# A change to a kernel

A Trainium2 kernel in raw Bass. Each change is traced through the code before it is run; then its result is given, and at the end why.

## The kernel

This version passes the check below. Parts that the changes do not touch are left out, as marked.

~~~python
from contextlib import ExitStack
import concourse.bass as bass
from concourse import mybir
F32 = mybir.dt.float32
BF16 = mybir.dt.bfloat16
I32 = mybir.dt.int32
U32 = mybir.dt.uint32
ALU = mybir.AluOpType
ACT = mybir.ActivationFunctionType
AX = mybir.AxisListType.X
P = 128
LN_EPS = 1e-5
# ... lines 13 to 18 left out
GROUPS = [[0], [1, 2], [3, 4], [5, 6], [7]]
class Lane:
    def __init__(self, sem):
        self.sem, self.count, self.ops, self.seen, self.last = sem, 0, [], {}, None
    def wait(self, *tokens):
        for sem, value in tokens:
            if self.seen.get(sem.name, 0) < value:
                self.seen[sem.name] = value
                self.ops.append(lambda e, s=sem, v=value: e.wait_ge(s, v))
    def do(self, instruction, *after):
        self.wait(*after)
        self.count += 1
        self.ops.append(lambda e: instruction(e).then_inc(self.sem, 1))
        self.last = (self.sem, self.count)
        return self.last
    def then(self, instruction, *after):
        return self.do(instruction, self.last, *after)
    def quiet(self, instruction):
        self.ops.append(instruction)
    def dma(self, transfer, gate, *after):
        self.wait(*after)
        gate.count += 16
        self.ops.append(lambda e: transfer(e).then_inc(gate.sem, 16))
        return (gate.sem, gate.count)
class Gate:
    def __init__(self, sem):
        self.sem, self.count = sem, 0
# ... lines 46 to 53 stand in the diff
        return tokens
class Ring:
# ... lines 56 to 64 stand in the diff
def build(nc, a):
    B, S, D = a["x"].shape
    T = a["fside"].shape[2]
    E, _, I = a["WgT"].shape
    DC, IC, ST = D // P, I // P, S // P
    BT = B * T
    SCALE = float(D) ** -0.5
    EW = 2 * DC * I + IC * D
    GT = [len(g) * ST for g in GROUPS]
    RT = [2 * n + E - 1 for n in GT]
    NTM, RTM = max(GT), max(RT)
    assert sum(GROUPS, []) == list(range(B)) and D == 2 * P and T == 64 and S == 512 and I == 512
    ctx = ExitStack()
    with ctx:
        def sb(name, shape, dt=F32):
            return ctx.enter_context(nc.sbuf_tensor(name, shape, dt))
        def sem(name):
            return ctx.enter_context(nc.semaphore(name))
        def gate(name):
            return Gate(sem(name))
        expert_w = sb("expert_w", [P, E, EW])
        shared_w = sb("shared_w", [P, EW])
# ... lines 87 to 93 stand in the diff
        actT = Slot(sb("actT", [P, I]))
        rows_in = Ring([Slot(sb(f"rows_in{i}", [P, D]), gate(f"s_rows_in{i}")) for i in range(2)])
        rowsT = Ring([Slot(sb(f"rowsT{i}", [P, D])) for i in range(2)])
        rows_out = Ring([Slot(sb(f"rows_out{i}", [P, D]), gate(f"s_rows_out{i}")) for i in range(2)])
        picked = Ring([Slot(sb(f"picked{i}", [P, D]), gate(f"s_picked{i}")) for i in range(3)])
        score = Slot(sb("score", [P, ST, T]), gate("s_score"))
# ... lines 100 to 103 left out
        values = sb("values", [P, B // 2, D])
# ... lines 105 to 117 left out
        before = sb("before", [P, P])
# ... lines 119 to 128 left out
                      t=sb(f"ln_{k}_t", [P, ST])) for k in ("att", "moe0", "moe1", "mix0", "mix1", "lin")}
        sm = {k: sb(f"sm_{k}", [P, ST]) for k in ("amax", "asum", "rmax", "rsum", "ws", "bs", "A", "B", "t")}
        prob = sb("prob", [P, NTM, E])
        prob2 = sb("prob2", [P, NTM, E])
        hot = [sb(f"hot{k}", [P, NTM, E]) for k in range(2)]
        chosen = sb("chosen", [P, NTM + 1, E])
        posn = sb("posn", [P, NTM + 1, E])
        rt = sb("rt", [P, NTM, E])
        rt2 = sb("rt2", [P, E, E])
        rs = {k: sb(f"rs_{k}", [P, n]) for k, n in
              dict(best=NTM, tiles=E, base=E, pos=NTM, cum=E, eid=RTM).items()}
        cmp_id = sb("cmp_id", [P, RTM, E])
        slot_of = [[sb(f"slot_of{g}{k}", [P, NTM], U32) for k in range(2)] for g in range(2)]
# ... lines 142 to 151 stand in the diff
        at = [0]
        def temp(n, dt=F32):
            v = tail[:, at[0]:at[0] + n]
            at[0] += n
            return v.bitcast(dt) if dt is not F32 else v
        ctxT = temp(DC * BT).rearrange("p (c n) -> p c n", c=DC)
        wk, wv, wq, ws = (temp(DC * D).rearrange("p (c n) -> p c n", c=DC) for _ in range(4))
# ... lines 159 to 161 left out
        tern_i = temp(DC * D, I32).rearrange("p (c n) -> p c n", c=DC)
# ... lines 163 to 171 left out
        GX, GF, BR, ASC, BCW, BCB = 0, 2, 4, 7, 8, 9
# ... lines 173 to 202 left out
        V.wait(gates_ok)
        GX0, GX1, GF0, GF1 = (scal[:, k:k + 1] for k in (GX, GX + 1, GF, GF + 1))
# ... lines 205 to 217 left out
        def bank_for(pe=PE):
            b = misc.next()
            PE.wait(*b.take())
# ... lines 221 to 233 left out
        PE.wait(ctx_in, small_in, ident_ok, ones_ok, prep_ok)
# ... lines 235 to 237 left out
        PE.wait(V.last)
# ... lines 239 to 245 left out
        def late_prologue():
# ... lines 247 to 260 left out
            PE.wait(late_in)
# ... lines 262 to 268 left out
        def norm_stats(k, x, ok, first=0):
            s, st = ln[k], {}
# ... lines 271 to 274 left out
            def aggregate():
                V.wait(V.last)
                for i in range(ST):
                    V.do(lambda e, i=i: e.bn_aggr(s["mv"][:, first + i, :], s["stats"][:, i, :]))
            def power():
                c = V.then(lambda e: e.tensor_scalar(var, s["mv"][:, first:first + ST, 1], LN_EPS, None, ALU.add))
                st["r"] = G.do(lambda e: e.tensor_tensor(r, var, halves[:, :], ALU.pow), c)
            def newton():
                V.do(lambda e: e.tensor_tensor(t, r, r, ALU.mult), st["r"])
                V.then(lambda e: e.tensor_tensor(t, t, var, ALU.mult))
                V.then(lambda e: e.tensor_scalar(t, t, -0.5, 1.5, ALU.mult, ALU.add))
                ok[0] = V.then(lambda e: e.tensor_tensor(r, r, t, ALU.mult))
            return [stats, aggregate, power, newton]
        def normalize(k, x, i, at, stats_ok):
            s, slot = ln[k], normed.next()
            slot.ready = V.do(lambda e: e.tensor_scalar(slot.ap[:, :], x[:, i, :], s["mv"][:, at, 0:1], s["r"][:, at:at + 1],
                                                        ALU.subtract, ALU.mult), stats_ok, *slot.take())
            slot.free = []
# ... lines 293 to 299 stand in the diff
                    b = bank_for()
                    for n, slot in enumerate(slots):
                        PE.wait(slot.ready)
                        for c in range(DC):
# ... lines 304 to 310 stand in the diff
                    box[:] = [V.last]
# ... lines 312 to 318 stand in the diff
            first = GROUPS[gi].index(b) * ST
            key = f"moe{gi % 2}"
            half = (b % 2) * T
            stats1, stats2, lnT1, lnT2 = [None], [None], [], []
            def load():
                x = xs[b] = stream.next()
                x.ready = SP.dma(lambda e: e.dma_start(x.ap[:, :, :], a["x"][b].rearrange("(i p) d -> p i d", p=P)),
                                 x.gate, *x.take())
                st["side"] = SP.dma(lambda e: e.dma_start(score.ap[:, :, :], a["fside"][b].rearrange("(i p) d -> p i d", p=P)),
                                    score.gate, *score.take())
            def arrived():
                V.wait(xs[b].ready)
                V.do(lambda e: e.tensor_scalar(score.ap[:, :, :], score.ap[:, :, :], side_w, None, ALU.mult), st["side"])
            def scores():
                bk = bank_for()
                PE.wait(*lnT1, *attn_ready)
                for i in range(ST):
# ... lines 336 to 345 stand in the diff
            def softmax():
                sc, m = score.ap, sm["amax"]
                V.then(lambda e: e.tensor_reduce(m[:, :], sc[:, :, :], AX, ALU.max))
# ... lines 349 to 355 stand in the diff
                V.then(lambda e: e.reciprocal(sm["asum"][:, :], sm["asum"][:, :]))
                st["sum"] = V.then(lambda e: e.tensor_scalar(sm["asum"][:, :], sm["asum"][:, :], GX0, None, ALU.mult))
            def turn():
                bk, w = bank_for(), st["w"]
                PE.wait(st["e"])
                for i in range(ST):
                    f = lambda e, i=i: e.transpose(bk.ap[:, i * P:(i + 1) * P], w.ap[:, i * P:(i + 1) * P], ident[:, :])
                    done = PE.do(f) if i == ST - 1 else PE.quiet(f)
                st["eT"] = A.do(lambda e: e.activation(w.ap[:, 512:1024], bk.ap[:, :], ACT.Copy), done)
                bk.free = [st["eT"]]
            def weigh(h):
                def step():
                    bk, w, x = bank_for(), st["w"], xs[b].ap
                    PE.wait(st["eT"])
                    for n in range(2):
                        i = 2 * h + n
                        f = lambda e, i=i, n=n: e.matmul(bk.ap[:, n * D:(n + 1) * D], w.ap[half:half + T, 512 + i * P:512 + (i + 1) * P],
                                                         values[half:half + T, b // 2, :], start=True, stop=True)
                        done = PE.do(f) if n else PE.quiet(f)
                    if h == 1:
                        w.free = [done]
                    for n in range(2):
                        i = 2 * h + n
                        V.do(lambda e, i=i, n=n: e.scalar_tensor_tensor(
                            out=x[:, i, :], in0=bk.ap[:, n * D:(n + 1) * D], scalar=sm["asum"][:, i:i + 1], in1=x[:, i, :],
                            op0=ALU.mult, op1=ALU.add), done, st["sum"])
                    bk.free = [V.last]
# ... lines 383 to 392 stand in the diff
                    PE.quiet(lambda e, o=o: e.matmul(o, ones[0:1, :], row_rb[0:1, :], start=True, stop=False))
                    for c in range(DC):
# ... lines 395 to 401 stand in the diff
                st["p"] = A.last
            def sigmoid():
                pr = prob[:, first:first + ST, :]
# ... lines 405 to 413 stand in the diff
            pr, p2, ch, rb = prob[:, 0:n, :], prob2[:, 0:n, :], chosen[:, 0:n, :], rt[:, 0:n, :]
            best = rs["best"][:, 0:n]
            def wide_(v):
                return v.unsqueeze(2).to_broadcast([P, n, E])
            def choose(k):
                rank = rank8[:, :].unsqueeze(1).to_broadcast([P, n, E])
                def step():
                    src, top, h = (pr, p2)[k], share[par][k][:, 0:n], hot[k][:, 0:n, :]
                    V.then(lambda e, s=src, t=top: e.tensor_reduce(t, s, AX, ALU.max))
                    V.then(lambda e, s=src, t=top: e.tensor_tensor(rb, s, wide_(t), ALU.is_equal))
                    V.then(lambda e: e.tensor_tensor(rb, rb, rank, ALU.mult))
                    V.then(lambda e: e.tensor_reduce(best, rb, AX, ALU.max))
                    V.then(lambda e, h=h: e.tensor_tensor(h, rank, wide_(best), ALU.is_equal))
                    if k == 0:
                        V.then(lambda e, h=h: e.scalar_tensor_tensor(out=p2, in0=h, scalar=-2.0, in1=pr, op0=ALU.mult, op1=ALU.add))
                return step
            def choice():
# ... lines 431 to 435 left out
            def count():
                bk = bank_for()
                PE.wait(V.last, consts_ok)
# ... lines 439 to 446 left out
            def place():
                total = posn[:, n, :]
                t2 = rt2[:, :, :]
                tiles, base, cum = (rs[k][:, :] for k in ("tiles", "base", "cum"))
# ... lines 451 to 457 left out
            def place_rows():
                pos, base = posn[:, 0:n, :], rs["base"][:, :]
                V.then(lambda e: e.tensor_tensor(pos, pos, base.unsqueeze(1).to_broadcast([P, n, E]), ALU.add))
                for k in range(2):
                    V.then(lambda e, k=k: e.tensor_tensor(rb, hot[k][:, 0:n, :], pos, ALU.mult))
                    V.then(lambda e: e.tensor_reduce(rs["pos"][:, 0:n], rb, AX, ALU.add))
                    V.then(lambda e, k=k: e.tensor_copy(slot_of[par][k][:, 0:n], rs["pos"][:, 0:n]), *gathers_done[par])
            def place_owners():
                cum = rs["cum"][:, :]
                cm = cmp_id[:, 0:R, :]
                V.then(lambda e: e.tensor_tensor(cm, cum.unsqueeze(1).to_broadcast([P, R, E]),
                                                 tile_id[:, 0:R].unsqueeze(2).to_broadcast([P, R, E]), ALU.is_le))
# ... lines 470 to 556 stand in the diff
            bg, bu = w["banks"]
            h = w["act"] = act.next()
            t = A.do(lambda e: e.activation(h.ap[:, :], bg.ap[:, :], ACT.Tanh, scale=0.5), w["gate_ok"], *h.take())
            V.do(lambda e: e.scalar_tensor_tensor(out=h.ap[:, :], in0=h.ap[:, :], scalar=1.0, in1=bg.ap[:, :],
                                                  op0=ALU.add, op1=ALU.mult), t)
            w["h"] = V.then(lambda e: e.scalar_tensor_tensor(out=h.ap[:, :], in0=h.ap[:, :], scalar=0.5, in1=bu.ap[:, :],
# ... lines 563 to 568 stand in the diff
            for c in range(IC):
# ... lines 570 to 639 stand in the diff
            stats, lnT = [None], mixT[b]
            waiting = []
            def gather(i, k):
                def step():
                    y = picked.next()
                    y.ready = G.dma(lambda e: e.indirect_dma_start(
                        out=y.ap[:, :], out_offset=None, in_=outs_dram[par][0:RT[gi] * P, :],
                        in_offset=bass.IndirectOffsetOnAxis(ap=slot_of[par][k][:, first + i:first + i + 1], axis=0)),
                        y.gate, *stored[gi].values(), *y.take())
                    waiting.append((i, k, y))
                return step
            def add():
                i, k, y = waiting.pop(0)
# ... lines 653 to 657 left out
            ahead = len(picked.slots)
            steps = order[:ahead]
            for g in order[ahead:]:
                steps += [add, g]
            steps += [add] * ahead + [lambda: V.wait(V.last)]
# ... lines 663 to 669 left out
        def feature(b, ec):
            def step():
                bk = bank_for()
                PE.wait(*mixT[b])
                for c in range(DC):
                    f = lambda e, c=c: e.matmul(bk.ap[:, :], feat_w[:, c, ec * P:(ec + 1) * P], out_work.ap[:, c * S:(c + 1) * S],
                                                start=c == 0, stop=c == DC - 1)
                    done = PE.do(f) if c == DC - 1 else PE.quiet(f)
                if ec == DC - 1:
                    out_work.free = [done]
                feat_ok[b, ec] = V.do(lambda e: e.tensor_copy(featT[ec].ap[:, :], bk.ap[:, :]), done, *feat_read[ec])
                bk.free = [feat_ok[b, ec]]
# ... lines 682 to 685 left out
        def sum_unit(u):
            b, ec, m, w, ready = u
            PE.wait(ready)
            if (ec, m) == (0, 0):
                PE.wait(*rho_bank.take())
# ... lines 691 to 697 left out
        def tanh_steps(b, ec):
            def unit(m):
                def step():
# ... lines 701 to 703 left out
                    for n in range(2):
                        t = b * T + 2 * m + n
                        z, f, c = w.ap[:, n * S:(n + 1) * S], featT[ec].ap[:, :], txtT[:, ec, t:t + 1]
                        if on_scalar:
                            ready = A.do(lambda e, z=z, f=f, c=c: e.activation(z, f, ACT.Tanh, bias=c), feat_ok[b, ec], *free)
# ... lines 709 to 712 left out
                    else:
                        ready = A.do(lambda e: e.activation(w.ap[:, :], w.ap[:, :], ACT.Tanh), V.last)
# ... lines 715 to 718 left out
            steps = [unit(m) for m in range(T // 2)]
# ... lines 720 to 725 left out
        def mix_out(b):
            st = {}
# ... lines 728 to 732 left out
            def turn():
                w, bk = st["w"], bank_for()
                PE.wait(st["ev"])
# ... lines 736 to 753 left out
            def weigh_with(out, vec):
                def step():
                    cv = vec[:, b * T:(b + 1) * T].unsqueeze(1).to_broadcast([P, ST, T])
                    V.then(lambda e: e.tensor_tensor(rho[:, :, :], rho_e[:, :, :], cv, ALU.mult))
                    V.then(lambda e: e.tensor_reduce(sm[out][:, :], rho[:, :, :], AX, ALU.add))
                    V.then(lambda e: e.tensor_tensor(sm[out][:, :], sm[out][:, :], sm["rsum"][:, :], ALU.mult))
# ... lines 760 to 772 left out
            def apply_to_x():
                V.wait(V.last)
                for i in range(ST):
                    V.do(lambda e, i=i: e.tensor_scalar(x.ap[:, i, :], x.ap[:, i, :], sm["A"][:, i:i + 1], sm["B"][:, i:i + 1],
                                                        ALU.mult, ALU.add))
                V.wait(V.last)
            def quantize(i):
                def step():
                    s, o = normalize("lin", x.ap, i, i, stats4[0]), normed.next()
                    q = out_work.ap[:, S:2 * S].bitcast(BF16)[:, i * D:(i + 1) * D]
                    V.then(lambda e: e.tensor_scalar(o.ap[:, :], s.ap[:, :], inv_step, 0.0, ALU.mult, ALU.max), *o.take())
                    V.do(lambda e: e.tensor_scalar(s.ap[:, :], s.ap[:, :], inv_step, 0.0, ALU.mult, ALU.min))
                    V.then(lambda e: e.tensor_tensor(s.ap[:, :], s.ap[:, :], o.ap[:, :], ALU.add))
                    V.then(lambda e: e.tensor_scalar(s.ap[:, :], s.ap[:, :], QMAX, -QMAX, ALU.min, ALU.max))
                    V.then(lambda e: e.tensor_scalar(q, s.ap[:, :], ROUND, ROUND, ALU.add, ALU.subtract), *(out_work.take() if i == 0 else []))
                    s.free, o.free = [], []
                return step
            def turn_quant():
                w, bk = out_work, bank_for()
                pb, q = bk.ap[:, :].bitcast(BF16), w.ap[:, S:2 * S].bitcast(BF16)
                PE.wait(V.last)
                for n in range(ST * DC):
                    f = lambda e, n=n: e.transpose(pb[:, n * P:(n + 1) * P], q[:, n * P:(n + 1) * P], identb[:, :])
                    done = PE.do(f) if n == ST * DC - 1 else PE.quiet(f)
                st["qT"] = V.do(lambda e: e.tensor_copy(w.ap[:, 0:S].bitcast(BF16), pb), done)
                bk.free = [st["qT"]]
            def linear(h):
                def step():
                    w, bk = out_work, bank_for()
                    qT = w.ap[:, 0:S].bitcast(BF16)
                    PE.wait(st["qT"])
# ... lines 804 to 817 left out
                    if h == 1:
                        slot = xs[b]
# ... lines 820 to 825 left out
        def mix(gi):
            g = GROUPS[gi]
            steps = mix_in(g[0]) + [feature(g[0], 0), feature(g[0], 1)]
            for n, b in enumerate(g):
                out = unfinished[:]
                steps += out[:1] + merge(tanh_steps(b, 0), out[1:])
                a1 = tanh_steps(b, 1)
                flush = a1.pop()
                more = []
                if n + 1 < len(g):
                    a1 = merge(a1, mix_in(g[n + 1]) + [feature(g[n + 1], 0)])
                    more = [feature(g[n + 1], 1)]
                steps += a1 + [flush] + more
                unfinished[:] = mix_out(b)
            return steps
        late_prologue()
        temps_read = [PE.last, V.last]
        experts_in = [None]
        def load_weights():
            load_expert(shared_w[:, :], a["WgsT"], a["WusT"], a["WdsT"])
            zero_rows(rows_dram[0])
            for k in range(E):
                load_expert(expert_w[:, k, :], a["WgT"][k], a["WuT"][k], a["WdT"][k], *(temps_read if k >= E - 2 else []))
            zero_rows(rows_dram[1])
            experts_in[0] = g_exp.token()
# ... lines 851 to 874 stand in the diff
        block = ctx.enter_context(nc.Block())
        for name, lane in (("sync", SP), ("gpsimd", G), ("scalar", A), ("vector", V), ("tensor", PE)):
            def body(e, lane=lane):
                for op in lane.ops:
                    op(e)
            {"sync": block.sync, "gpsimd": block.gpsimd, "scalar": block.scalar, "vector": block.vector,
             "tensor": block.tensor}[name](body)
class _Later:
    def __init__(self, xs, b):
        self.xs, self.b = xs, b
    @property
    def ap(self):
        return self.xs[self.b].ap
    def __getitem__(self, key):
        return self.xs[self.b].ap[key]
def kernel(**inputs):
# ... lines 891 to 894 left out
    B, T = i["ctx_1024"].shape[0], i["ctx_1024"].shape[1]
    D = i["x"].shape[2]
# ... lines 897 to 924 left out
~~~

## The check

Each version is built for the chip and then run in the instruction-level simulator with its race detector on. The run must end, and the outputs must be finite and agree with the reference within bounds. A version can fail by a data race, a semaphore race, a deadlock, NaN or inf, wrong values, a read of memory that it has not written, or a refusal by the build. The simulator fills memory that was never written with NaN and refuses most reads of bytes that still belong to an earlier tile. The race detector takes semaphore waits and drains, with what follows from them, as order. Queue order serves between TensorE's matmuls and transposes, except in the row-tile case below; on another engine it does not order a compute instruction's write after an earlier compute instruction's read, whatever the distance. It also counts as data races, when nothing orders them, two engines on one PSUM bank and 32-partition quadrant, reads included; two matmuls from different row tiles of one tiling mode into one bank and quadrant; and two Pool instructions in which different Q7 cores both read or both write the same 16 partitions, the cores being counted from each operand's start partition. A wait on an engine's compute instruction covers its earlier compute instructions. Most reads of SBUF or PSUM bytes last written under another tensor's name are refused, padding included.

## Change 1, to the kernel above

~~~diff
--- before.py
+++ after.py
@@ -46,8 +46,8 @@
     def token(self):
         return (self.sem, self.count)
 class Slot:
-    def __init__(self, ap, gate=None):
-        self.ap, self.gate, self.free, self.ready = ap, gate, [], None
+    def __init__(self, ap, gate=None, pool_gate=None):
+        self.ap, self.gate, self.pool_gate, self.free, self.ready = ap, gate, pool_gate, [], None
     def take(self):
         assert self.free is not None, "taken before its last user gave it back"
         tokens, self.free = self.free, None
@@ -56,9 +56,12 @@
     def __init__(self, slots):
         self.slots, self.at = slots, -1
     def next(self):
-        self.at += 1
-        slot = self.slots[self.at % len(self.slots)]
-        return slot
+        for _ in self.slots:
+            self.at += 1
+            slot = self.slots[self.at % len(self.slots)]
+            if slot.free is not None:
+                return slot
+        assert False, "all slots are held"
 def merge(*lists):
     keyed = [((i + 0.5) / len(l), n, i, s) for n, l in enumerate(lists) for i, s in enumerate(l)]
     return [s for _, _, _, s in sorted(keyed, key=lambda k: k[:3])]
@@ -87,7 +90,7 @@
         stream = Ring([Slot(sb(f"x{i}", [P, ST, D]), gate(f"s_x{i}")) for i in range(6)])
         normT = Slot(sb("normT", [P, DC * S]))
         featT = [Slot(sb(f"featT{c}", [P, S])) for c in range(DC)]
-        normed = Ring([Slot(sb(f"normed{i}", [P, D]), gate(f"s_normed{i}")) for i in range(4)])
+        normed = Ring([Slot(sb(f"normed{i}", [P, D]), gate(f"s_normed{i}"), gate(f"s_scatter{i}")) for i in range(4)])
         wide = Ring([Slot(sb(f"wide{i}", [P, 1024])) for i in range(4)])
         attn_work, out_work = Slot(sb("attn_work", [P, 1024])), Slot(sb("out_work", [P, 1024]))
         act = Ring([Slot(sb(f"act{i}", [P, I])) for i in range(2)])
@@ -142,10 +145,11 @@
         share = [[sb(f"share{g}{k}", [P, NTM]) for k in range(2)] for g in range(2)]
         owner = [sb(f"owner{g}", [P, RTM], I32) for g in range(2)]
         banks = [Slot(ctx.enter_context(nc.psum_tensor(f"bank{i}", [P, 512], F32))) for i in range(8)]
-        up_banks = Ring([(banks[0], banks[1]), (banks[2], banks[3])])
+        up_banks = [(banks[0], banks[1]), (banks[2], banks[3])]
         actT_bank, row_bank, rho_bank = banks[4], banks[5], banks[6]
         misc = Ring([banks[7], banks[0], banks[1], banks[2], banks[3], banks[4], banks[5]])
         rows_dram = [nc.dram_tensor(f"rows_by_expert{g}", (RTM * P, D), F32, kind="Internal").ap() for g in range(2)]
+        norm_dram = nc.dram_tensor("norm_rows", (NTM, P, D), F32, kind="Internal").ap()
         outs_dram = [nc.dram_tensor(f"expert_rows{g}", (RTM * P, D), F32, kind="Internal").ap() for g in range(2)]
         V, A, PE, G, SP = (Lane(sem(n)) for n in ("s_vector", "s_scalar", "s_tensor", "s_gpsimd", "s_sync"))
         tail = expert_w[:, E - 2:E, :].rearrange("p e n -> p (e n)")
@@ -293,7 +297,7 @@
             return slot
         def chunks(slot):
             return slot.ap[:, :].rearrange("p (c n) -> p c n", c=DC)
-        def transpose_norm(k, x, first, stats_ok, box, target):
+        def transpose_norm(k, x, first, stats_ok, box, target, keep=None):
             def pair(h):
                 def step():
                     slots = [normalize(k, x, i, first + i, stats_ok[0]) for i in (2 * h, 2 * h + 1)]
@@ -304,7 +308,7 @@
                             f = lambda e, n=n, c=c, s=slot: e.transpose(b.ap[:, (n * DC + c) * P:(n * DC + c + 1) * P],
                                                                         s.ap[:, c * P:(c + 1) * P], ident[:, :])
                             done = PE.do(f) if c == DC - 1 else PE.quiet(f)
-                        slot.free = [done]
+                        slot.free = [done] + ([keep(2 * h + n, slot)] if keep else [])
                     out = chunks(target).rearrange("p c (i n) -> p i c n", n=P)[:, 2 * h:2 * h + 2, :, :]
                     b.free = [V.do(lambda e: e.tensor_copy(out, b.ap[:, :].rearrange("p (i c n) -> p i c n", i=2, c=DC)),
                                    done, *(target.take() if h == 0 else []))]
@@ -312,7 +316,8 @@
                 return step
             return [pair(0), pair(1)]
         xs = {}
-        moe_ok = {}
+        normT_ok = {}
+        kept, norm_read = {}, {}
         def attend(b):
             st = {}
             gi = next(i for i, g in enumerate(GROUPS) if b in g)
@@ -336,10 +341,10 @@
                     o = bk.ap[:, i * T:(i + 1) * T]
                     PE.quiet(lambda e, o=o: e.matmul(o, ones[0:1, :], row_qb[0:1, b * T:(b + 1) * T], start=True, stop=False))
                     for c in range(DC):
-                        f = lambda e, o=o, c=c, i=i: e.matmul(o, normT.ap[:, c * S + i * P:c * S + (i + 1) * P],
+                        f = lambda e, o=o, c=c, i=i: e.matmul(o, attn_work.ap[:, c * S + i * P:c * S + (i + 1) * P],
                                                               keysq[:, c, b * T:(b + 1) * T], start=False, stop=c == DC - 1)
                         done = PE.do(f) if c == DC - 1 and i == ST - 1 else PE.quiet(f)
-                normT.free = [done]
+                st["scored"] = done
                 sc = score.ap
                 bk.free = [V.do(lambda e: e.scalar_tensor_tensor(out=sc[:, :, :], in0=bk.ap[:, 0:ST * T].rearrange("p (i t) -> p i t", t=T),
                                                                  scalar=SCALE, in1=sc[:, :, :], op0=ALU.mult, op1=ALU.add), V.last, done)]
@@ -349,7 +354,7 @@
                 V.then(lambda e: e.tensor_tensor(sc[:, :, :], sc[:, :, :], m[:, :].unsqueeze(2).to_broadcast([P, ST, T]), ALU.subtract))
                 w = st["w"] = attn_work
                 ex = st["ex"] = w.ap[:, 0:ST * P].rearrange("p (i t) -> p i t", t=P)[:, :, half:half + T]
-                st["e"] = A.do(lambda e: e.activation(ex, sc[:, :, :], ACT.Exp), V.last, *w.take())
+                st["e"] = A.do(lambda e: e.activation(ex, sc[:, :, :], ACT.Exp), V.last, st["scored"])
                 score.free = [st["e"]]
             def sums():
                 V.do(lambda e: e.tensor_reduce(sm["asum"][:, :], st["ex"], AX, ALU.add), st["e"])
@@ -383,10 +388,14 @@
                 return step
             def attended():
                 V.wait(V.last)
-            def normed_moe():
-                moe_ok[b] = stats2[0]
+            def keep(i, slot):
+                tok = SP.dma(lambda e: e.dma_start(norm_dram[first + i], slot.ap[:, :]), slot.gate, slot.ready,
+                             *norm_read.get(first + i, []))
+                kept[first + i] = tok
+                return tok
             def logits():
                 bk = bank_for()
+                normT_ok[b] = lnT2
                 PE.wait(*lnT2)
                 for i in range(ST):
                     o = bk.ap[:, i * E:(i + 1) * E]
@@ -395,7 +404,6 @@
                         f = lambda e, o=o, c=c, i=i: e.matmul(o, normT.ap[:, c * S + i * P:c * S + (i + 1) * P], router_w[:, c, :],
                                                               start=False, stop=c == DC - 1)
                         done = PE.do(f) if c == DC - 1 and i == ST - 1 else PE.quiet(f)
-                normT.free = [done]
                 pr = prob[:, first:first + ST, :]
                 bk.free = [A.do(lambda e: e.activation(pr, bk.ap[:, 0:ST * E].rearrange("p (i n) -> p i n", n=E), ACT.Exp, scale=-1.0),
                                 done, *prob_free)]
@@ -405,9 +413,9 @@
                 V.do(lambda e: e.tensor_scalar(pr, pr, 1.0, None, ALU.add), st["p"])
                 V.then(lambda e: e.reciprocal(pr, pr))
             x = _Later(xs, b)
-            return ([load, arrived] + norm_stats("att", x, stats1) + transpose_norm("att", x, 0, stats1, lnT1, normT)
+            return ([load, arrived] + norm_stats("att", x, stats1) + transpose_norm("att", x, 0, stats1, lnT1, attn_work)
                     + [scores, softmax, sums, turn, weigh(0), weigh(1), attended] + norm_stats(key, x, stats2, first)
-                    + [normed_moe] + transpose_norm(key, x, first, stats2, lnT2, normT) + [logits, sigmoid])
+                    + transpose_norm(key, x, first, stats2, lnT2, normT, keep) + [logits, sigmoid])
         prob_free = []
         def route(gi):
             par, n, R, group = gi % 2, GT[gi], RT[gi], GROUPS[gi]
@@ -470,87 +478,104 @@
                 V.then(lambda e: e.tensor_reduce(rs["eid"][:, 0:R], cm, AX, ALU.add))
                 placed[gi] = V.then(lambda e: e.tensor_scalar(owner[par][:, 0:R], rs["eid"][:, 0:R], float(E - 1), None, ALU.min),
                                     *owner_free[par])
+            rows = {}
+            def reload(i):
+                def step():
+                    slot = rows[i] = normed.next()
+                    slot.ready = SP.dma(lambda e: e.dma_start(slot.ap[:, :], norm_dram[i]), slot.gate, kept[i], *slot.take())
+                    norm_read[i] = [slot.ready]
+                return step
             def scatter(i):
                 def step():
-                    b, key = group[i // ST], f"moe{par}"
-                    slot = normalize(key, xs[b].ap, i % ST, i, moe_ok[b])
+                    slot = rows[i]
                     for k in range(2):
                         tok = G.dma(lambda e, k=k: e.indirect_dma_start(
                             out=rows_dram[par], out_offset=bass.IndirectOffsetOnAxis(ap=slot_of[par][k][:, i:i + 1], axis=0),
-                            in_=slot.ap[:, :], in_offset=None), slot.gate, slot.ready, placed[gi], *rows_free[par],
+                            in_=slot.ap[:, :], in_offset=None), slot.pool_gate, slot.ready, placed[gi], *rows_free[par],
                             g_zero.token())
                     slot.free = [tok]
-                    scattered.setdefault(gi, {})[slot.gate.sem.name] = tok
+                    scattered.setdefault(gi, {})[slot.pool_gate.sem.name] = tok
                 return step
-            return [choose(0), choose(1), choice, count, place, place_rows, place_owners] + [scatter(i) for i in range(n)]
+            moves = [s for i in range(n + 2) for s in ([scatter(i - 2)] if i > 1 else []) + ([reload(i)] if i < n else [])]
+            return [choose(0), choose(1), choice, count, place, place_rows, place_owners] + moves
         placed, scattered = {}, {}
         gathers_done = [[], []]
         owner_free = [[], []]
         rows_free = [[], []]
-        tiles = [(gi, "shared", i) for gi in range(len(GROUPS)) for i in range(GT[gi])]
-        tiles = []
-        for gi in range(len(GROUPS)):
-            tiles += [(gi, "shared", i) for i in range(GT[gi])] + [(gi, "routed", s) for s in range(RT[gi])]
+        units = []
         work = {}
         stored = {}
+        HALF = S // 2
+        def shared_units(b):
+            return [("shared", b, h, k) for h in range(2) for k in range(2)]
+        def routed_units(gi):
+            return [("routed", gi, s, None) for s in range(RT[gi])]
+        def is_routed(n):
+            return n < len(units) and units[n][0] == "routed"
         def fetch(n):
-            if n >= len(tiles) or tiles[n][1] != "routed":
+            if not is_routed(n) or "rows" in work.get(n, {}):
                 return
-            gi, _, s = tiles[n]
+            _, gi, s, _ = units[n]
             r = work.setdefault(n, {})["rows"] = rows_in.next()
             r.ready = SP.dma(lambda e: e.dma_start(r.ap[:, :], rows_dram[gi % 2][s * P:(s + 1) * P, :]), r.gate,
                              *r.take(), *scattered[gi].values())
         def turn_rows(n):
-            if n >= len(tiles):
+            if not is_routed(n) or "rowsT" in work.get(n, {}):
                 return
-            gi, kind, s = tiles[n]
-            w = work.setdefault(n, {})
-            if kind == "routed":
-                r = w["rows"]
-                w["owner_ok"] = placed[gi]
-            else:
-                b = GROUPS[gi][s // ST]
-                r = normalize(f"moe{gi % 2}", xs[b].ap, s % ST, s, moe_ok[b])
+            fetch(n)
+            _, gi, s, _ = units[n]
+            w = work[n]
+            r = w["rows"]
             PE.wait(r.ready, *row_bank.take())
             for c in range(DC):
                 f = lambda e, c=c: e.transpose(row_bank.ap[:, c * P:(c + 1) * P], r.ap[:, c * P:(c + 1) * P], ident[:, :])
                 done = PE.do(f) if c == DC - 1 else PE.quiet(f)
-            r.free = [done]
-            if kind == "routed":
-                rows_free[gi % 2] = [done]
-            w["rows_ok"] = done
-        def copy_rows(n):
-            if n >= len(tiles):
-                return
-            w = work[n]
+            r.free = rows_free[gi % 2] = [done]
             t = w["lhsT"] = rowsT.next()
-            w["rowsT"] = V.do(lambda e: e.tensor_copy(t.ap[:, :], row_bank.ap[:, 0:D]), w["rows_ok"], *t.take())
+            w["rowsT"] = V.do(lambda e: e.tensor_copy(t.ap[:, :], row_bank.ap[:, 0:D]), done, *t.take())
             row_bank.free = [w["rowsT"]]
         N1 = DC * I
         def gate_products(n):
-            gi, kind, s = tiles[n]
-            w = work[n]
-            w["banks"] = up_banks.next()
-            PE.wait(w["rowsT"], experts_in[0])
+            kind, gi, s, _ = units[n]
+            w = work.setdefault(n, {})
+            w["banks"] = up_banks[n % 2]
+            PE.wait(experts_in[0])
             if kind == "routed":
-                PE.wait(w["owner_ok"])
+                PE.wait(w["rowsT"], placed[gi])
                 def load_owner(e):
                     w["e"] = e.value_load(owner[gi % 2][0:1, s:s + 1], min_val=0, max_val=E - 1)
                 PE.quiet(load_owner)
-            weights = expert_w[:, :, :].rearrange("p e n -> p (e n)")
-            w["rhs"] = lambda lo, m: (shared_w[:, lo:lo + m] if kind == "shared"
-                                      else weights[:, bass.ds(w["e"] * EW + lo, m)])
-            w["gate_ok"] = products(w, w["banks"][0], 0)
+            else:
+                PE.wait(*normT_ok[gi])
+            w["gate_ok"] = products(n, w["banks"][0], 0)
         def up_products(n):
+            kind, b, h, k = units[n]
             w = work[n]
-            w["up_ok"] = products(w, w["banks"][1], N1)
-            w["lhsT"].free = [w["up_ok"]]
-        def products(w, bank, lo):
+            w["up_ok"] = products(n, w["banks"][1], N1)
+            if kind == "routed":
+                w["lhsT"].free = [w["up_ok"]]
+            elif (h, k) == (1, 1):
+                normT.free = [w["up_ok"]]
+        def expert_rows(w, lo, n):
+            return expert_w[:, :, :].rearrange("p e n -> p (e n)")[:, bass.ds(w["e"] * EW + lo, n)]
+        def products(n, bank, lo):
+            kind, _, h, k = units[n]
+            w = work[n]
             PE.wait(*bank.take())
-            t = w["lhsT"].ap
-            for c in range(DC):
-                f = lambda e, c=c: e.matmul(bank.ap[:, :], t[:, c * P:(c + 1) * P], w["rhs"](lo + c * I, I), start=c == 0, stop=c == DC - 1)
-                done = PE.do(f) if c == DC - 1 else PE.quiet(f)
+            if kind == "routed":
+                t = w["lhsT"].ap
+                for c in range(DC):
+                    f = lambda e, c=c: e.matmul(bank.ap[:, :], t[:, c * P:(c + 1) * P], expert_rows(w, lo + c * I, I),
+                                                start=c == 0, stop=c == DC - 1)
+                    done = PE.do(f) if c == DC - 1 else PE.quiet(f)
+            else:
+                for j in range(2):
+                    for c in range(DC):
+                        at = lo + c * I + (2 * k + j) * P
+                        f = lambda e, c=c, j=j, at=at: e.matmul(bank.ap[:, j * HALF:(j + 1) * HALF], shared_w[:, at:at + P],
+                                                                normT.ap[:, c * S + h * HALF:c * S + (h + 1) * HALF],
+                                                                start=c == 0, stop=c == DC - 1)
+                        done = PE.do(f) if (j, c) == (1, DC - 1) else PE.quiet(f)
             return done
         def gate_act(n):
             w = work[n]
@@ -563,6 +588,8 @@
                                                              op0=ALU.mult, op1=ALU.mult), w["up_ok"])
             bg.free = bu.free = [w["h"]]
         def turn_act(n):
+            if not is_routed(n):
+                return
             w = work[n]
             h = w["act"]
             PE.wait(w["h"], *actT_bank.take())
@@ -570,70 +597,66 @@
                 f = lambda e, c=c: e.transpose(actT_bank.ap[:, c * P:(c + 1) * P], h.ap[:, c * P:(c + 1) * P], ident[:, :])
                 done = PE.do(f) if c == IC - 1 else PE.quiet(f)
             h.free = [done]
-            w["turned"] = done
-        def copy_act(n):
-            w = work[n]
-            w["actT"] = A.do(lambda e: e.activation(actT.ap[:, :], actT_bank.ap[:, :], ACT.Copy), w["turned"], *actT.take())
+            w["actT"] = A.do(lambda e: e.activation(actT.ap[:, :], actT_bank.ap[:, :], ACT.Copy), done, *actT.take())
             actT_bank.free = [w["actT"]]
         def narrow(n):
-            gi, kind, s = tiles[n]
-            w = work[n]
+            kind, gi, s, k = units[n]
+            w = work.pop(n)
+            if kind == "shared":
+                b, h, bank = gi, s, actT_bank
+                PE.wait(w["h"], *(bank.take() if k == 0 else []))
+                for i in range(2):
+                    for j in range(2):
+                        at = 2 * N1 + (2 * k + j) * D
+                        f = lambda e, i=i, j=j, at=at: e.matmul(bank.ap[:, i * D:(i + 1) * D],
+                                                                w["act"].ap[:, j * HALF + i * P:j * HALF + (i + 1) * P],
+                                                                shared_w[:, at:at + D], start=(k, i, j) == (0, 0, 0), stop=(k, i, j) == (1, 1, 1))
+                        done = PE.do(f) if (i, j) == (1, 1) else PE.quiet(f)
+                w["act"].free = [done]
+                if k == 1:
+                    x = xs[b].ap[:, 2 * h:2 * h + 2, :]
+                    bank.free = [V.do(lambda e: e.scalar_tensor_tensor(out=x, in0=bank.ap[:, :].rearrange("p (i d) -> p i d", d=D),
+                                                                       scalar=GF0, in1=x, op0=ALU.mult, op1=ALU.add), done)]
+                return
             PE.wait(w["actT"], *row_bank.take())
             for c in range(IC):
                 f = lambda e, c=c: e.matmul(row_bank.ap[:, 0:D], actT.ap[:, c * P:(c + 1) * P],
-                                            w["rhs"](2 * N1 + c * D, D), start=c == 0, stop=c == IC - 1)
+                                            expert_rows(w, 2 * N1 + c * D, D), start=c == 0, stop=c == IC - 1)
                 done = PE.do(f) if c == IC - 1 else PE.quiet(f)
             actT.free = [done]
-            w["done"] = done
-            if kind == "routed" and s == RT[gi] - 1:
+            if s == RT[gi] - 1:
                 owner_free[gi % 2] = [done]
-        def add_or_store(n):
-            gi, kind, s = tiles[n]
-            done = work.pop(n)["done"]
-            if kind == "shared":
-                x = xs[GROUPS[gi][s // ST]].ap[:, s % ST, :]
-                row_bank.free = [V.do(lambda e: e.scalar_tensor_tensor(out=x, in0=row_bank.ap[:, 0:D], scalar=GF0, in1=x,
-                                                                       op0=ALU.mult, op1=ALU.add), done)]
-            else:
-                y = rows_out.next()
-                row_bank.free = [V.do(lambda e: e.tensor_copy(y.ap[:, :], row_bank.ap[:, 0:D]), done, *y.take())]
-                tok = SP.dma(lambda e: e.dma_start(outs_dram[gi % 2][s * P:(s + 1) * P, :], y.ap[:, :]), y.gate,
-                             row_bank.free[0], *gathers_done[gi % 2])
-                y.free = [tok]
-                stored.setdefault(gi, {})[y.gate.sem.name] = tok
-        def expert_steps(gi):
-            lo = sum(GT[:gi]) + sum(RT[:gi])
-            hi = lo + GT[gi] + RT[gi]
-            last = hi == len(tiles)
-            steps = []
-            for n in range(lo, hi + last):
-                def gate_step(n=n):
-                    if n == lo and n not in work:
-                        turn_rows(n)
-                        copy_rows(n)
-                    if n < len(tiles):
-                        gate_products(n)
-                def turn_step(n=n):
-                    if n - 1 in work:
-                        turn_act(n - 1)
-                        copy_act(n - 1)
-                    if n + 1 < hi:
-                        turn_rows(n + 1)
-                        copy_rows(n + 1)
-                    for m in ([n + 3] if n > lo else [n + 1, n + 2, n + 3]):
-                        if m < hi:
-                            fetch(m)
-                def up_step(n=n):
-                    if n < len(tiles):
-                        up_products(n)
-                def down_step(n=n):
-                    if n - 1 in work:
-                        narrow(n - 1)
-                        add_or_store(n - 1)
-                    if n < len(tiles):
-                        gate_act(n)
-                steps += [gate_step, turn_step, up_step, down_step]
-            return steps
+            y = rows_out.next()
+            row_bank.free = [V.do(lambda e: e.tensor_copy(y.ap[:, :], row_bank.ap[:, 0:D]), done, *y.take())]
+            tok = SP.dma(lambda e: e.dma_start(outs_dram[gi % 2][s * P:(s + 1) * P, :], y.ap[:, :]), y.gate,
+                         row_bank.free[0], *gathers_done[gi % 2])
+            y.free = [tok]
+            stored.setdefault(gi, {})[y.gate.sem.name] = tok
+        def expert_steps(more, drain=False):
+            lo = len(units)
+            units.extend(more)
+            hi = lo + len(more)
+            def gate_step(n):
+                turn_rows(n)
+                if n < hi:
+                    gate_products(n)
+            def turn_step(n):
+                if n - 1 in work:
+                    turn_act(n - 1)
+                if n + 1 < hi:
+                    turn_rows(n + 1)
+                for m in ([n + 3] if n > lo else [n + 1, n + 2, n + 3]):
+                    if m < hi:
+                        fetch(m)
+            def up_step(n):
+                if n < hi:
+                    up_products(n)
+            def down_step(n):
+                if n - 1 in work:
+                    narrow(n - 1)
+                if n < hi:
+                    gate_act(n)
+            return [lambda n=n, f=f: f(n) for n in range(lo, hi + drain) for f in (gate_step, turn_step, up_step, down_step)]
         def mix_in(b):
             gi = next(i for i, g in enumerate(GROUPS) if b in g)
             first, par = GROUPS[gi].index(b) * ST, gi % 2
@@ -851,24 +874,36 @@
         def run(steps):
             for s in steps:
                 s()
-        def attends(gi):
-            return [s for b in GROUPS[gi] for s in attend(b)] + route(gi)
         NG = len(GROUPS)
-        first = attends(0)
-        run(first[:1])
+        ahead = attend(0)
+        run(ahead[:1])
         load_weights()
-        run(first[1:])
+        run(ahead[1:])
         misc.slots, misc.at = [banks[7]], 0
+        for b in GROUPS[0][1:]:
+            run(merge(expert_steps(shared_units(b - 1)), attend(b)))
+        run(merge(expert_steps(shared_units(GROUPS[0][-1])), route(0)))
         for gi in range(NG):
-            tile_steps = expert_steps(gi)
-            run(tile_steps[:4])
-            beside = [tile_steps[4:]]
-            if gi + 1 < NG:
-                beside.append(attends(gi + 1))
-            if gi:
-                beside.append(mix(gi - 1))
-            run(merge(*beside))
-        misc.slots = [banks[i] for i in (7, 0, 1, 2, 3, 4, 5)]
+            routed = routed_units(gi)
+            after = GROUPS[gi + 1] if gi + 1 < NG else []
+            side = mix(gi - 1) if gi else []
+            parts = max(len(after), 1)
+            for k in range(parts):
+                if k:
+                    more = shared_units(after[k - 1])
+                else:
+                    more = shared_units(GROUPS[gi][-1]) if gi else []
+                n = len(routed) * (k + 1) // parts - len(routed) * k // parts
+                more, routed = more + routed[:n], routed[n:]
+                m = -(-len(side) // (parts - k))
+                beside, side = side[:m], side[m:]
+                other = attend(after[k]) if after else []
+                if other and k == parts - 1:
+                    other = other + route(gi + 1)
+                pipe = expert_steps(more, gi == NG - 1)
+                run(pipe[:4])
+                run(merge(*[l for l in (pipe[4:], other, beside) if l]))
+        misc.slots, misc.at = [banks[i] for i in (7, 0, 1, 2, 3, 4, 5)], -1
         on_scalar_too[0] = False
         run(mix(NG - 1) + unfinished)
         SP.wait(*[t for x in stream.slots for t in x.free])
~~~

### Trace

1. Hunks, in order.
 - `Slot` gains `pool_gate`, and `Ring.next` now skips slots whose `free` is None.
 - `normed` (4 slots) gains gates `s_scatter0..3`.
 - `up_banks` becomes a list, and DRAM `norm_dram` (NTM, P, D) is new.
 - `transpose_norm` gains `keep`. `moe_ok` gives way to `normT_ok`, `kept` and `norm_read`.
 - `attend`: the first transpose goes to `attn_work`, and exp waits on `st["scored"]`. `keep` stores rows, and `logits` no longer frees `normT`.
 - `route`: `reload` plus `scatter` replace a second normalize.
 - Expert tiles become `units`. Shared ones use `shared_w` as stationary and `normT` as moving, and accumulate into `actT_bank`.
 - `expert_steps` and the driver loop are rewritten.

2. `attn_work` is [P,1024] and the target needs DC*S = 1024. V writes it after `target.take()`, PE reads it in `scores`, and A writes `ex` after `V.last` and `st["scored"]`. `turn` transposes all 128 columns per block, so 64 of them hold stale normalized x. Are they used? They land on the other 64 partitions, and `weigh` reads only `w.ap[half:half + T, ...]`. They are finite and unused. The next take waits for the PE token of `weigh(1)`, which follows `st["eT"]`. V's read in `sums` is covered by the later `V.then`. Any prologue fill of `attn_work` is in left-out lines.

3. `normT` is taken in the second transpose, step 19 of the 23 in `attend`, and given back only by `up_products` of shared unit (1,1). Can the assertion fire?
 - That give-back is pipe step 14, index 10 of `pipe[4:]`.
 - E is not printed; 8 is used as an example, so RT is 15 or 23.
 - Iteration 0, k=1: 12 units, 10.5/44 = 0.24 against 19.5/46 = 0.42.
 - Iteration 1, k=0: 10.5/56 = 0.19 against 19.5/23 = 0.85.
 - Iteration 3: 10.5/104 = 0.10 against 19.5/38 = 0.51.
 - Batch 0's shared units all pass `up_products` before iteration 0.
 The give-back comes first each time. The token is on PE after `logits`, so it covers that read too.

4. `keep` and `norm_dram`. SP stores slot to DRAM after `slot.ready`, and `slot.free = [done] + [keep(...)]` holds the slot for both readers. `reload(i)` waits `kept[i]`, so the DRAM read follows the full completion count. A later `keep` waits `norm_read[first + i]`. Route(gi) is traced wholly before the next group's `attend`, so that token is the right one. The largest index is 7, within NTM = 8. On `slot.gate`, each DMA starts only after the previous user's tokens, so two are never in flight on it. The two scatters use `pool_gate`, and only the count after both is waited on.

5. `normed` slots held by reloads. The order is r0, r1, s0, r2, s1, r3, so at most two are held. `pair` and `quantize` each need two distinct slots, and `Ring.next` advances past held ones and finds them.

6. `quantize` ends with `s.free, o.free = [], []`. Can `reload`, now an SP write, overtake V's reads? Its own tokens would not stop it.
 - SP is one in-order issuer. Each routed `narrow` makes SP wait for `row_bank.free[0]`, a V token that covers all earlier V work. `fetch` waits for a PE token that follows PE waits on V.
 - Iteration 2, k=1: r0 is at 30.5/46 = 0.663. Narrow waits are at (3.5+4m)/60, the last before it at 0.658. `mix_out` precedes the final tanh run, so its quantize steps fall near 0.53 to 0.61. This is covered.
 - Iteration 3: r0 is at 30.5/38 = 0.803, and narrow waits are 0.038 apart. Quantize steps fall roughly at 0.77 to 0.81, by an estimate that uses left-out step counts. The slot r0 takes would be one used two quantize steps earlier, or one. Whether an SP wait lies between depends on unprinted lengths. This is a possible race, not an established one.
 - Iterations 0, 1 and 4 have no quantize beside reloads.

7. Shared arithmetic. `at = lo + c * I + (2 * k + j) * P` picks weight column block 2k+j of chunk c, and the moving operand is 256 rows of chunk c. Output half j is hidden block 2k+j by rows. `narrow` uses stationary `act[:, j*HALF + i*P ...]` and weights `2*N1 + (2k+j)*D`, and adds into `x[:, 2h:2h+2, :]`. The indices agree.

8. PSUM bits. In `products`, the start for j=1 clears the bank's bits after group j=0 is complete, and the data stays. In `narrow`, only (k,i,j) = (0,0,0) starts. The Trainium skill's PSUM page says that start clears bits over the whole 2 KiB bank, and that a later matmul on clear bits overwrites. So i=1 begins with an overwrite and both halves then accumulate over k=0,1. `actT_bank` is taken at k=0 and freed at k=1. `turn_act` of the first routed unit comes after `narrow` of the last shared one, and the previous routed unit's `turn_act` comes before the first take.

9. Rings.
 - `rows_in` (2 slots): `turn_step(n)` turns n+1, then fetches n+3, leaving n+2 and n+3 held.
 - `rowsT` (2 slots): n and n+1 are held until `up_products(n)`.
 - `act`: `narrow(n-1)` precedes `gate_act(n)`.
 - `up_banks[n % 2]` alternates, and each pair is freed by V's product.
 - `misc` is only bank 7 during the pipeline, so no bank is shared there.

10. Pipeline seams. The last unit of one `expert_steps` is turned and narrowed in the first four steps of the next, which `run(pipe[:4])` executes before `mix` starts. All of `stored[gi]` thus exists before a gather. The last call drains.

11. `slot_of` and `share` parity. Route(gi+1) runs beside mix(gi-1). In iteration 3, the second batch's gathers and adds end near 0.53, against `choose(0)` at 23.5/38 = 0.62 and `place_rows` at 0.75. `place_rows` also waits on `gathers_done`.

12. `stream` (6 slots). Batch 6 reuses batch 0's slot, and `mix_out(0)` lies in the first half of mix(1). Batch 7 reuses batch 1's slot, finished in iteration 2. Each is given back in time.

13. Deadlock. Every wait names a token already traced, so the trace order is a valid execution order and no cycle forms. Each write to x by a shared `narrow` waits on PE, which waited on the normalization that read x.

14. Weighing. No printed line gives a certain fault. The riskiest access is `reload` writing a `normed` slot that `quantize` left with an empty `free`. SP's earlier wait on `row_bank.free[0]` closes it wherever a routed store lies between, and iteration 3 leaves a narrow doubt. A pass is the likelier forecast, with a data race as the alternative.

Verdict before the run: it passes the check (chance of passing: 64 in 100).

### Result

The version produced NaN or inf.

~~~text
NonfiniteError: expert_rows1 has 2304 nan elements, 7.03125% of the runs that the gather moves
~~~

## Trying a fix

The message says that 2304 elements in the rows gathered from `expert_rows1` are NaN. A gather moves 128 rows of 256 elements, 32768 in all, so 7.03125% is nine whole rows, as from tiles never stored. The change's driver computes `n` from `len(routed)`, though `routed = routed[:n], routed[n:]` has already shortened that list. With trace step 3's example E = 8, group 1 has 23 routed units: `k = 0` takes 11, then `k = 1` takes 12*2//2 - 12*1//2 = 6. Tiles 17 to 22 are never run, and `stored[gi]` cannot wait for them. Groups 0 and 2 lose units too; group 0's gathers likely missed the lost tiles. A repair can divide what remains by the parts left, as `m` does for `side`; the slip stands nowhere else in print.

~~~diff
--- before.py
+++ after.py
@@ -894,5 +894,5 @@
                 else:
                     more = shared_units(GROUPS[gi][-1]) if gi else []
-                n = len(routed) * (k + 1) // parts - len(routed) * k // parts
+                n = len(routed) // (parts - k)
                 more, routed = more + routed[:n], routed[n:]
                 m = -(-len(side) // (parts - k))
~~~

With the patch, 23 units split into 11 and 12, 15 into 7 and 8, and a single part takes all. Every routed tile is then stored before its gather, and `owner_free` is set by the last unit. The pipes regain the lengths that the trace assumed. The remaining risk is step 6's: `quantize` leaves an empty `free`, so a `reload` in iteration 3 might overtake its reads; an intervening SP wait probably prevents that. Chance of passing: 80 in 100.

The patched version failed with a data race.

~~~text
RaceCondition: Single-core race (core 0)
WRITE(normed2) without proper synchronization with prior op WRITE(normed2) that updates s_normed2 to 256, but this WRITE only waited on s_normed2 >= 240. The prior op is SDMA packets on HWDGE queue of SP (qSPDynamicHW) engines 0,1,2,3,4,5,6,7,8,9,10,11,12,13,14,15 (#281 on engine 0).
Prior Instruction I-622 :  SP DMACopy wait:S[s_normed0]>=240 out=[dt.float32@normed2_set:[[256, 128], [1, 256]]] in=[dt.float32@norm_rows_set:[[256, 128], [1, 256]]] queue=qSPDynamicHW mode=Copy oob_is_err=True cce_op=AluOpType.bypass single_packet=False ant_dge_precooked=True  update:S[s_normed2]+=16
[cut]
~~~

### A second try, on top of the first

The first try's cause held: the NaN is gone, and the race that step 6 of the trace feared shows behind it. The prior op, I-622, is an SP DMA from `norm_rows` into `normed2`, so it is a `reload`; it raises `s_normed2` to 256. The text is cut before the second instruction, which is likely a vector write in `quantize`: V had waited only for a `keep` token, `s_normed2` at 240. `quantize` then ends with `s.free, o.free = [], []`. That was enough while only V wrote these slots, but the change lets `reload` take one with nothing to wait for from V, so SP's write is unordered against V's. The slots must be returned with V's last token, which covers every read and write of both in that step. In `transpose_norm`, `pair` already replaces the empty list that `normalize` sets.

~~~diff
--- before.py
+++ after.py
@@ -809,5 +809,5 @@
                     V.then(lambda e: e.tensor_scalar(s.ap[:, :], s.ap[:, :], QMAX, -QMAX, ALU.min, ALU.max))
                     V.then(lambda e: e.tensor_scalar(q, s.ap[:, :], ROUND, ROUND, ALU.add, ALU.subtract), *(out_work.take() if i == 0 else []))
-                    s.free, o.free = [], []
+                    s.free, o.free = [V.last], [V.last]
                 return step
             def turn_quant():
~~~

A `reload` that inherits either slot now waits on V for the step's last instruction, so it can no longer meet the vector accesses. The token is already traced when SP waits on it, so no cycle forms, and V's own wait on it agrees with queue order. Both `slot.gate` counts stay as they were. What remains is a fault in left-out lines or another order that this race hid; a pass is likely. Chance of passing: 86 in 100.

The patched version passed the check.

The passing run confirms both patches together: every routed unit runs, and `reload` waits for `quantize`; it was not run on a chip. This cures both faults. For `o` the token is two instructions later than its last read, so a `reload` into it waits for those two as well. The first forecast's "an intervening SP wait probably prevents that" was false, and rested on left-out step counts. `normalize` still sets `slot.free = []`, worth mending although its printed callers replace it.

## Why change 1 failed

A cumulative split needs the full length; a list cut at each pass needs its remainder divided by the parts left. With two parts about a quarter of the tiles is always dropped, whatever E is. Before the change one `expert_steps(gi)` covered all of `RT[gi]`. The code and the message together settle that a chip would be harmed on these inputs: rows were routed to dropped tiles, and the gather would read whatever the DRAM held.

The second rule: a slot's `free` must hold tokens that cover its last accesses on every engine, unless the next user is ordered after them anyway. Before, `scatter` called `normalize`, so V was the writer in the printed lines, and its own waits served.

The trace in hindsight. Step 10 went wrong: "All of `stored[gi]` thus exists before a gather." It checked how the last unit of one call drains into the next, and assumed that the calls together hold all RT units. The 56 of step 3 uses the slice line's 11 at k=0, but no step ran it at k=1 on the list as it then stands.

Step 3 used "12 units" for iteration 0, k=1. The failing code gives 4 shared + 4 routed = 8, so the fraction is 10.5/28 = 0.375, still before 0.42. Step 6 used a denominator of 60 for iteration 2, k=1. With 4 + 6 = 10 units it is 36, and the last narrow wait before 0.663 is at 23.5/36 = 0.653. Summing the slices, 11 + 6 against 23, would have exposed the loss. In the patched version the 12 and the 60 are right.

Step 14's "No printed line gives a certain fault" is therefore false. Step 6 named the race that the second run reported, but let it hang on whether a wait for another purpose happened to fall between. The empty `free` itself was the thing to judge. Step 4 passed over it too: its reason that each DMA on `slot.gate` starts only after the previous user's tokens gives nothing after `quantize`, which handed on none, so it does not show that a `reload` and the `keep` before it "are never in flight" together.

To carry over. When a change deals a work list out over several calls, run the split by hand with the list as it stands at each pass, and check that the slices sum to the whole. A wait on a dictionary of recorded stores cannot reveal a store that was never made. When a new engine begins to write a shared slot, check that every user gives it back with a token, or that the new engine is ordered after that user's accesses anyway.
